# A change to a kernel

A Trainium2 kernel in raw Bass. Each change is traced through the code before it is run; then its result is given, and at the end why.

## The inputs

From the reference program:

~~~python
kernel_name = 'mk_audio_tower_d2_tok_audfeat1024_r4_10583d'
~~~

The reference program's inputs, by name, type and shape:

~~~text
x: float32 [64, 64, 256]
L0_tok_W1: float32 [1024, 256]
L0_tok_b1: float32 [256]
L0_tok_W2: float32 [256, 256]
L0_tok_b2: float32 [256]
L0_attn_w_q: float32 [256, 256]
L0_attn_w_k: float32 [256, 256]
L0_attn_w_v: float32 [256, 256]
L0_attn_w_o: float32 [256, 256]
L0_ffn_w_gate: float32 [256, 8]
L0_ffn_w_expert: float32 [256, 256]
L0_ffn_b_expert: float32 [256]
L1_attn_phazor_real: float32 [256]
L1_attn_phazor_imag: float32 [256]
L1_attn_phazor_init_real: float32 [256]
L1_attn_phazor_init_imag: float32 [256]
L1_attn_last_conv_real: float32 [256]
L1_attn_last_conv_imag: float32 [256]
L1_ffn_Wg: float32 [256, 8]
L1_ffn_W1: float32 [8, 256, 512]
L1_ffn_W2: float32 [8, 256, 512]
L1_ffn_W3: float32 [8, 512, 256]
~~~

## The kernel

This version passes the check below. Parts that the changes do not touch are left out, as marked.

~~~python
from contextlib import ExitStack
import concourse.bass as bass
from concourse import mybir
F32 = mybir.dt.float32
BF16 = mybir.dt.bfloat16
I32 = mybir.dt.int32
ALU = mybir.AluOpType
ACT = mybir.ActivationFunctionType
AX = mybir.AxisListType.X
def audio_tower_kernel(
    nc, x, W1, b1, W2, b2, w_q, w_k, w_v, w_o, w_gate, w_expert, b_expert,
    ph_re, ph_im, pi_re, pi_im, lc_re, lc_im, Wg, M1, M2, M3, out,
):
    P = 128
    B, V, T_IN = x.shape
    DM = W1.shape[1]
    CH = DM // P
# ... lines 18 to 20 left out
    TILES = NTOK // P
    TS = 4
    STEPS = TILES // TS
    SB = B // STEPS
    SN = TS * P
# ... lines 26 to 29 left out
    VW = HD + 1
# ... lines 31 to 35 left out
    EPS = 1e-5
    MAGIC = 12582912.0
    EARLY = 2 * TS
    FIRST = TILES - TS
    FULL_EARLY, FULL = ((2 * n * P - E * (P - 1) + P - 1) // P for n in (EARLY, FIRST))
# ... lines 41 to 47 left out
    HALVED = [FULL + n for n, kind in enumerate(ORDER) if kind == "T"]
# ... lines 49 to 55 left out
    xs = nc.dram_tensor("mixture_rows_in", [NTOK, DM], F32, kind="Internal").ap()
# ... lines 57 to 59 left out
    with ExitStack() as ctx:
        def sb(name, shape, dt=F32):
            return ctx.enter_context(nc.sbuf_tensor(name, shape, dt))
        def sem(name):
            return ctx.enter_context(nc.semaphore(name))
# ... lines 65 to 71 left out
        ident = sb("ident", [P, P])
# ... lines 73 to 98 left out
        H = sb("H", [P, TILES, DM])
# ... lines 100 to 102 left out
        xqT = sb("xqT", [P, CH, SN], BF16)
        oq = sb("oq", [P, TS, DM], BF16)
        oqT = sb("oqT", [P, CH, SN], BF16)
# ... lines 106 to 116 left out
        xT3 = sb("xT3", [P, CH * SN])[:]
        RT = sb("RT", [P, CH * SN])[:]
# ... lines 119 to 121 left out
        h1T = part(M1s, VX_W + STRIDE * DM, CH * SN).rearrange("p (c n) -> p c n", c=CH)
        xin = part(M3s, 0, 2 * SB * T_IN).rearrange("p (u b t) -> p u b t", u=2, b=SB)
        xr = part(M2s, 0, 2 * STRIDE * SN).rearrange("p (u r b l) -> p u r b l", u=2, r=STRIDE, b=SB)
# ... lines 125 to 127 left out
        xT = part(x1, 0, CH * SN).rearrange("p (c n) -> p c n", c=CH)
        wraw = part(KT, 0, 4 * CH * DM).rearrange("p (w n) -> p w n", w=4)
        wter = PT[:].rearrange("p a h k -> p (a h k)").bitcast(BF16).rearrange("p (w c n) -> p w c n", w=4, c=CH)
        uR = [part(ktok, u * CH * SN, CH * SN) for u in range(2)]
        uI = part(qtok, 0, CH * SN)
# ... lines 133 to 157 left out
        x4T = [m.rearrange("p (c n) -> p c n", c=CH) for m in
               [part(vtok, 0, CH * SN)] * (STEPS - 1) + [part(WT, 0, 2 * CH * SN).bitcast(F32)]]
# ... lines 160 to 167 left out
        def stats(n):
            return {k: sb(f"{k}_{n}", s) for k, s in dict(
                st=[P, TS, 6], mv=[P, TS, 2], ve=[P, TS], rstd=[P, TS], bs=[P, 2, TS], bv=[P, 2, TS], bve=[P, TS],
# ... lines 171 to 203 left out
        psum = ctx.enter_context(nc.psum_tensor("psum", [P, 8, 512], F32))
        bank = [psum[:, i, :] for i in range(8)]
        def banks(i):
            return psum[:, i:i + 2, :].rearrange("p a b -> p (a b)")
        d_w1, d_x0, d_x1, d_w2, d_b, d_att = (
            sem(n) for n in "d_w1 d_x0 d_x1 d_w2 d_b d_att".split())
        d_we, d_vec, d_moe, d_m3, d_vp = (
            sem(n) for n in "d_we d_vec d_moe d_m3 d_vp".split())
        d_xs = [sem(f"d_xs{i}") for i in range(STEPS)]
        d_fetch0, d_fetch1, d_deliver = (sem(n) for n in "d_fetch0 d_fetch1 d_deliver".split())
        v_spare_free, p_spare_rank, v_spare_hot, p_spare = (
            sem(n) for n in "v_spare_free p_spare_rank v_spare_hot p_spare".split())
        d_rows = [sem(f"d_rows{i}") for i in range(STEPS)]
        v_gate_table, v_gate_slot, p_gate_table = (
            sem(n) for n in "v_gate_table v_gate_slot p_gate_table".split())
        g_const, g_pow, g_input_im, g_turned, v_state_re, v_state_im = (
            sem(n) for n in "g_const g_pow g_input_im g_turned v_state_re v_state_im".split())
        g_decay = sem("g_decay")
        v_tile, v_dst, v_ssm_added = (sem(n) for n in "v_tile v_dst v_ssm_added".split())
        v_chain, v_ask, v_batch_in, v_xq_rows, v_batch_att, v_oq_rows = (
            sem(n) for n in "v_chain v_ask v_batch_in v_xq_rows v_batch_att v_oq_rows".split())
        v_att_added, v_norm2, v_scales, v_qk, v_less_max, v_probsT = (
            sem(n) for n in "v_att_added v_norm2 v_scales v_qk v_less_max v_probsT".split())
        v_att_rows, v_abs_sum, v_ternary, v_ssm_out, v_mask = (
            sem(n) for n in "v_att_rows v_abs_sum v_ternary v_ssm_out v_mask".split())
        v_mask2, v_slot_expert, v_exp, v_gated, v_gate_in = (
            sem(n) for n in "v_mask2 v_slot_expert v_exp v_gated v_gate_in".split())
        v_logit_gap, v_norm3_in, v_norm4_in, v_columns_read, v_hot, v_row, v_src = (
            sem(n) for n in "v_logit_gap v_norm3_in v_norm4_in v_columns_read v_hot v_row v_src".split())
        v_kept, v_ffn_added, v_ranked, v_scan_in = (sem(n) for n in "v_kept v_ffn_added v_ranked v_scan_in".split())
        v_norm1_in, v_att_scale, a_norm1, a_att_quant, a_in_quant, a_norm2 = (
            sem(n) for n in "v_norm1_in v_att_scale a_norm1 a_att_quant a_in_quant a_norm2".split())
        p_abs_sum, p_ternaryT, p_layer1, p_layer2, p_batch_in, p_xqT = (
            sem(n) for n in "p_abs_sum p_ternaryT p_layer1 p_layer2 p_batch_in p_xqT".split())
        p_qkv, p_scores, p_values, p_batch_att, p_oqT, p_proj = (
            sem(n) for n in "p_qkv p_scores p_values p_batch_att p_oqT p_proj".split())
        p_norm2T, p_expert, p_places, p_places2, p_norm3T, p_ssm_rows = (
            sem(n) for n in "p_norm2T p_expert p_places p_places2 p_norm3T p_ssm_rows".split())
        p_norm4T, p_logits, p_slotT, p_up_h, p_up_g, p_actT = (
            sem(n) for n in "p_norm4T p_logits p_slotT p_up_h p_up_g p_actT".split())
        p_down, p_table = (
            sem(n) for n in "p_down p_table".split())
        a_norm3, a_norm4, a_ternaryT, a_pad, a_hidden, a_xqT = (
            sem(n) for n in "a_norm3 a_norm4 a_ternaryT a_pad a_hidden a_xqT".split())
        a_qkv, a_exp, a_oqT, a_norm2T, a_norm3T, a_norm4T = (
            sem(n) for n in "a_qkv a_exp a_oqT a_norm2T a_norm3T a_norm4T".split())
        a_pair_gate, a_gate, a_decay, a_slotT, a_silu, a_actT = (
# ... lines 251 to 258 stand in the diff
                eng.wait_ge(s, n)
        def done(slot, lag):
# ... lines 261 to 267 stand in the diff
            i = slot - lag
            return i if 0 <= i < STEPS else None
        LAGS = range(6)
        A_LAG, B_LAG, C_LAG, D_LAG, N_LAG, S_LAG = LAGS
        SLOTS_OF_STEPS = STEPS + C_LAG
        @block.sync
        def _(sp):
            w1_v = W1.rearrange("(v s r) d -> s v r d", s=2, r=STRIDE)
            xv = x.rearrange("b v t -> v b t")
            def load_x(i):
                s_x = (d_x0, d_x1)[i % 2]
                sp.dma_start(xin[0:64, i % 2], xv[:, SB * i:SB * (i + 1), :]).then_inc(s_x, 16)
                sp.dma_start(xin[64:128, i % 2, :, 0:T_IN - STRIDE],
                             xv[:, SB * i:SB * (i + 1), STRIDE:T_IN]).then_inc(s_x, 16)
            load_x(0)
            for s in range(2):
                sp.dma_start(W1s[64 * s:64 * s + 64], w1_v[s]).then_inc(d_w1, 16)
            for n, w in enumerate((w_q, w_k, w_v, w_o)):
                sp.dma_start(wraw[:, n, :].rearrange("p (c i) -> p c i", c=CH),
                             w.rearrange("(c p) i -> p c i", p=P)).then_inc(d_att, 16)
            sp.dma_start(W2s[:], W2.rearrange("(c p) d -> p c d", p=P)).then_inc(d_w2, 16)
            load_x(1)
            sp.dma_start(WE[:, :, 0:DM], w_expert.rearrange("(c p) d -> p c d", p=P)).then_inc(d_we, 16)
            sp.dma_start(WE[:, :, DM:], w_gate.rearrange("(c p) d -> p c d", p=P)).then_inc(d_we, 16)
            sp.dma_start(Wgs[:], Wg.rearrange("(c p) d -> p c d", p=P)).then_inc(d_we, 16)
            for i in range(2, STEPS):
                sp.wait_ge(a_plane, RH)
                wait(sp, a_sorted, i - 2)
                sp.wait_ge(v_plane, (STRIDE - RH) * (i - 1))
                load_x(i)
            sp.wait_ge(g_const, 19)
            for i in range(STEPS):
                sp.wait_ge(a_qkv, TS * (i + 1))
                if i > 0:
                    sp.wait_ge(p_values, BT * i)
                for b in range(BT):
                    for t in range(TS):
                        sp.dma_start(Vx[32 * t:32 * t + 32, b, t].rearrange("k h n -> k (h n)"),
                                     vtok[32 * b:32 * b + 32, t].rearrange("k h n -> k (h n)")).then_inc(d_vp, 16)
                if i == 1:
                    sp.wait_ge(a_sorted, STEPS - 1)
                    sp.wait_ge(v_plane, (STRIDE - RH) * STEPS)
                    sp.dma_start(M3s[:], M3.rearrange("e (c p) d -> p e c d", p=P)).then_inc(d_m3, 16)
                if i == 2:
                    sp.wait_ge(p_layer1, CH * STEPS)
                    sp.dma_start(M2s[:], M2.rearrange("e (c p) h -> p e c h", p=P)).then_inc(d_moe, 16)
            sp.wait_ge(p_values, BT * STEPS)
            sp.wait_ge(p_layer2, TS * STEPS)
            sp.dma_start(M1s[:], M1.rearrange("e (c p) h -> p e c h", p=P)).then_inc(d_moe, 16)
# ... lines 317 to 323 stand in the diff
        def _(pool):
            gp = nc.gpsimd
            gp.iota(row_no[:], pattern=[[1, P]], base=0, channel_multiplier=0,
                    allow_small_or_imprecise_dtypes=True).then_inc(g_const, 1)
            for t, v in ((ident_b, 0.0), (ident, 0.0), (tri_b, 1.0), (batch_mean, 1.0 / L), (ones_e, 1.0),
                         (ones, 1.0), (ones_b, 1.0), (mhalf, -0.5), (mask2, 0.0)):
                gp.memset(t[:], v).then_inc(g_const, 1)
            gp.iota(rank_w[:], pattern=[[-1, E]], base=E, channel_multiplier=0,
                    allow_small_or_imprecise_dtypes=True).then_inc(g_const, 1)
            gp.iota(slot_no[:], pattern=[[1, SLOTS]], base=0, channel_multiplier=0,
                    allow_small_or_imprecise_dtypes=True).then_inc(g_const, 1)
            pool.wait_ge(g_const, 12)
            for t in (ident_b, ident):
                gp.affine_select(out=t[:], in_=t[:], compare_op=ALU.not_equal, fill=1.0, base=0,
                                 pattern=[[-1, P]], channel_multiplier=1).then_inc(g_const, 1)
            gp.affine_select(out=tri_b[:], in_=tri_b[:], compare_op=ALU.is_ge, fill=0.0, base=0,
                             pattern=[[1, P]], channel_multiplier=-1).then_inc(g_const, 1)
            bm = batch_mean[:].rearrange("p (a b) -> p a b", b=L)
            gp.affine_select(out=bm, in_=bm, compare_op=ALU.is_ge, fill=0.0, base=0,
                             pattern=[[-L, BT], [0, L]], channel_multiplier=1).then_inc(g_const, 1)
            pool.wait_ge(g_const, 16)
# ... lines 345 to 366 left out
            def input_im(i):
                pool.wait_ge(v_scan_in, i + 1)
                wait(pool, v_ssm_out, i)
                gp.tensor_tensor(cbl(uI), cbl(xT3), table(Wi[:]), ALU.mult).then_inc(g_input_im, 1)
            def turn_re(i):
                uRs = uR[i % 2]
# ... lines 373 to 377 left out
            for slot in range(SLOTS_OF_STEPS):
# ... lines 379 to 387 left out
                if iB is not None:
                    power(SB1["rstd"][:], SB1["ve"][:])
# ... lines 390 to 393 left out
                if iN is not None:
                    wait(pool, a_norm3, TS * iN)
                    power(SE["rstd"][:], SE["ve"][:])
# ... lines 397 to 401 left out
                if iD is not None:
                    power(SD["rstd"][:], SD["ve"][:])
# ... lines 404 to 406 left out
            def rstd_norm3(i):
                pool.wait_ge(a_norm3, TS * i)
                power(SE["rstd"][:], SE["ve"][:])
            def rstd_norm4(i):
                wait(pool, a_norm4, TS * i)
                power(SR["rstd"][:], SR["ve"][:])
# ... lines 413 to 419 left out
            power(SD["rstd"][:], SD["ve"][:])
            def fetch(j):
# ... lines 422 to 432 left out
                rows = xs[0:(EARLY if j < FULL_EARLY else FIRST) * P, :] if j < FULL else xs
                gp.indirect_dma_start(xrow[:, j % 2, :], None, rows,
# ... lines 435 to 467 left out
            for j in range(SLOTS):
                split = j - 1 in HALVED
                if split:
# ... lines 471 to 481 left out
                if split:
# ... lines 483 to 487 left out
        def _(act):
            a = nc.scalar
            def pad(i):
                act.wait_ge((d_x0, d_x1)[i % 2], 32 * (i // 2 + 1))
                a.activation(xin[64:128, i % 2, :, T_IN - STRIDE:T_IN],
                             xin[64:128, i % 2, :, T_IN - STRIDE - 1:T_IN - STRIDE].to_broadcast([64, SB, STRIDE]),
                             ACT.Copy).then_inc(a_pad, 1)
            def sort_x(i):
                act.wait_ge(a_pad, i + 1)
                if i == 0:
                    for r in range(RH):
                        a.activation(xr[:, 0, r], xin_r[:, 0, r], ACT.Copy).then_inc(a_plane, 1)
                    return
                wait(act, p_layer1, CH * (i - 1))
                a.activation(xr[:, i % 2, 0:RH], xin_r[:, i % 2, 0:RH], ACT.Copy).then_inc(a_sorted, 1)
# ... lines 503 to 520 left out
            def norm(S, i, rows, ready, signal):
                act.wait_ge(ready, i + 1)
                for t in range(TS):
                    a.activation(rows[:, t, :], H[:, TS * i + t, :], ACT.Identity, bias=S["am"][:, t:t + 1],
                                 scale=S["rstd"][:, t:t + 1]).then_inc(signal, 1)
            def att_columns(i):
                act.wait_ge(p_oqT, i + 1)
                wait(act, p_proj, TS * i)
                a.activation(oqT[:].rearrange("p c n -> p (c n)"), bank[3].bitcast(BF16), ACT.Copy).then_inc(a_oqT, 1)
            def att_quant(i):
                act.wait_ge(v_att_scale, i + 1)
                for t in range(TS):
                    r = a.activation(O[i % 2][:, t, :], O[i % 2][:, t, :], ACT.Copy, bias=MAGIC,
                                     scale=SD["s"][:, t:t + 1])
                r.then_inc(a_att_quant, 1)
            def norm2_rows(i):
                act.wait_ge(v_norm2, i + 1)
                for t in range(TS):
                    a.activation(O[i % 2][:, t, :], H[:, TS * i + t, :], ACT.Identity, bias=SD["am"][:, t:t + 1],
                                 scale=SD["rstd"][:, t:t + 1]).then_inc(a_norm2, 1)
            def norm2_columns(i):
                act.wait_ge(p_norm2T, i + 1)
                a.activation(xT.rearrange("p c n -> p (c n)"), banks(0), ACT.Copy).then_inc(a_norm2T, 1)
            def expert_rows(i, tiles=range(TS)):
                wait(act, v_ffn_added, i)
                for t in tiles:
                    act.wait_ge(p_expert, TS * i + t + 1)
                    a.activation(EO[:, t, :], bank[6 + t % 2][:, 0:DE], ACT.Copy).then_inc(a_expert, 1)
            def keys_masked(i):
                act.wait_ge(v_qk, i + 1)
                kT = ktok[:, 1, :].rearrange("p (t n k) -> p t n k", t=TS, n=DBLK)
                for h in range(2):
                    r = a.activation(KT[:, :, :, 32 * h:32 * (h + 1)], kT, ACT.Copy, scale=head_mask[:, h:h + 1])
                r.then_inc(a_k_masked, 1)
            for slot in range(SLOTS_OF_STEPS):
# ... lines 556 to 573 left out
                if together:
# ... lines 575 to 577 left out
                    for t in range(TS):
                        r = a.activation(x1[:, t, :], H[:, TS * iB + t, :], ACT.Identity, bias=nm1[:, t:t + 1],
# ... lines 580 to 588 left out
                if together:
                    act.wait_ge(v_scales, iB + 1)
                    for t in range(TS):
                        r = a.activation(x1[:, t, :], x1[:, t, :], ACT.Copy, bias=MAGIC, scale=SB1["s"][:, t:t + 1])
                    r.then_inc(a_in_quant, 1)
                def embed(i):
                    for k in range(2):
                        act.wait_ge(p_layer2, TS * i + 2 * (k + 1))
                        r = a.activation(H[:, TS * i + 2 * k:TS * i + 2 * k + 2, :].rearrange("p t d -> p (t d)"),
                                         bank[6 + k], ACT.Copy)
                    r.then_inc(a_embed, 1)
                if iA == 0:
                    embed(0)
                    for c in range(CH):
                        act.wait_ge(p_ternaryT, c + 1)
                        a.activation(WT[:, c].rearrange("p w d -> p (w d)"), bank[4 + c].bitcast(BF16), ACT.Copy
# ... lines 605 to 607 left out
                if iB is not None:
                    act.wait_ge(p_xqT, iB + 1)
                    wait(act, p_qkv, TS * iB)
                    a.activation(xqT[:].rearrange("p c n -> p (c n)"), bank[4].bitcast(BF16), ACT.Copy).then_inc(a_xqT, 1)
# ... lines 612 to 617 left out
                if iB is not None:
# ... lines 619 to 623 left out
                    for t in range(TS):
                        act.wait_ge(p_qkv, TS * iB + t + 1)
                        qk = bank[(3, 5)[t % 2]]
                        a.activation(qtok[:, t, :], qk[:, 0:DM], ACT.Copy, scale=SB1["sw"][:, 0, t:t + 1])
                        a.activation(ktok[:, 0, DM * t:DM * (t + 1)], qk[:, DM:2 * DM], ACT.Copy,
                                     scale=SB1["sw"][:, 1, t:t + 1])
                        a.activation(vtok[:, t, :, 0:HD],
                                     bank[(2, 4)[t % 2]][:, 0:DM].rearrange("p (h d) -> p h d", d=HD),
                                     ACT.Copy, scale=SB1["sw"][:, 2, t:t + 1]).then_inc(a_qkv, 1)
# ... lines 633 to 636 left out
                if iN is not None:
# ... lines 638 to 641 left out
                    wait(act, g_input_im, iN)
                    a.activation(xT3, banks(0), ACT.Copy).then_inc(a_norm3T, 1)
                if iD is not None:
                    wait(act, v_xq_rows, done(slot, B_LAG))
                    if iD >= NORM2_ACT:
                        norm2_rows(iD)
                    norm2_columns(iD)
                if iB == 3:
                    keys_masked(iB)
                if iD is not None:
                    expert_rows(iD)
                if iB is not None and not (iB == 3):
                    keys_masked(iB)
            def norm4_columns(i):
                act.wait_ge(p_norm4T, i + 1)
                wait(act, p_logits, i)
                a.activation(x4T[i].rearrange("p c n -> p (c n)"), banks(0), ACT.Copy).then_inc(a_norm4T, 1)
            def table_rows(n):
                act.wait_ge(v_hot, n + 1)
                a.activation(tables[n][:, :, :, 1, :], in_slot[n], ACT.Copy, scale=row_p[:, 0:1]).then_inc(a_part, 1)
# ... lines 662 to 673 stand in the diff
            norm4_columns(1)
            act.wait_ge(p_scores, BT * STEPS)
            norm(SE, 2, N3_of[2], v_norm3_in, a_norm3)
            norm2_rows(STEPS - 1)
            gap_exp(1, slice(0, EARLY))
            norm2_columns(STEPS - 1)
            act.wait_ge(p_norm3T, 3)
            act.wait_ge(v_state_re, 2)
            act.wait_ge(g_input_im, 2)
            a.activation(xT3, banks(4), ACT.Copy).then_inc(a_norm3T, 1)
            table_rows(0)
            expert_rows(STEPS - 1)
            def last_norm3():
                act.wait_ge(d_xs[0], 16)
                norm(SE, 3, N3_of[3], v_norm3_in, a_norm3)
            def last_norm3_columns():
                act.wait_ge(p_norm3T, STEPS)
                act.wait_ge(v_columns_read, 1)
                for c in range(CH):
                    r = a.activation(xT3[:, SN * c:SN * (c + 1)], bank[(1, 7)[c]], ACT.Copy)
# ... lines 694 to 697 left out
            def late_norm4_columns(i):
                act.wait_ge(p_norm4T, i + 1)
                act.wait_ge(p_logits, i)
                for c in range(CH):
                    r = a.activation(x4T[i][:, c, :], bank[(1, 7)[c]], ACT.Copy)
                r.then_inc(a_norm4T, 1)
            def slot_rows(j, u):
                act.wait_ge(p_slotT, j + 1)
                a.activation(xrT[:, u].rearrange("p c n -> p (c n)"), bank[0][:, 0:DM], ACT.Copy).then_inc(a_slotT, 1)
# ... lines 707 to 709 left out
            def slot_act(j, u):
                act.wait_ge(p_actT, j + 1)
                a.activation(actT[:, u].rearrange("p c n -> p (c n)"), bank[4 + u], ACT.Copy).then_inc(a_actT, 1)
            def slot_out(j):
# ... lines 714 to 721 left out
                a.activation(yrow[:, j % 4, :], bank[6][:, 0:DM], ACT.Copy, scale=gate_slot[:, COLUMN[j]:COLUMN[j] + 1]
# ... lines 723 to 759 left out
        def _(dve):
# ... lines 761 to 769 left out
            def ask(ins):
                asked[0] += 1
                ins.then_inc(v_ask, 1)
            def answered(later=0):
                dve.wait_ge(g_pow, asked[0] - later)
            def sort_x(i):
                dve.wait_ge(a_pad, i + 1)
                wait(dve, p_layer1, CH * (i - 1))
                for r in range(RH, STRIDE):
                    v.tensor_copy(xr[:, i % 2, r], xin_r[:, i % 2, r]).then_inc(v_plane, 1)
            sort_x(0)
            dve.wait_ge(g_const, 16)
            ln(v.tensor_reduce(head_sum[:], ident[:].rearrange("p (b d) -> p b d", d=HD), AX, ALU.add))
# ... lines 783 to 793 left out
            ln(v.tensor_scalar(bias3[:], hi, ident[:, 0:1], None, ALU.mult))
            own()
            ln(v.tensor_tensor(bias_rest, bias_rest, mid, ALU.subtract))
            ln(v.scalar_tensor_tensor(bias3[:], mid, ident[:, 1:2], bias3[:], ALU.mult, ALU.add))
            own()
            v.scalar_tensor_tensor(bias3[:], bias_rest, ident[:, 2:3], bias3[:], ALU.mult, ALU.add).then_inc(v_biases, 1)
# ... lines 800 to 827 left out
            ask(v.tensor_tensor(t[2], t[14], t[15], ALU.add))
# ... lines 829 to 884 left out
            def norm_stats(S, rows, written=None):
                read = []
                for t_ in range(TS):
                    if written is not None and t_ < TS - 1:
                        own(written[t_])
                    elif written is not None:
                        dve.wait_ge(*written[t_])
                    read.append(ln(v.bn_stats(S["st"][:, t_, :], rows(t_))))
                for t_ in range(TS):
                    own(read[t_])
                    ln(v.bn_aggr(S["mv"][:, t_, :], S["st"][:, t_, :]))
                own()
            def ask_rstd(S):
                ask(v.tensor_scalar(S["ve"][:], S["mv"][:, :, 1], EPS, None, ALU.add))
            def minus_mean(S, signal):
                v.scalar_tensor_tensor(S["am"][:], S["mv"][:, :, 0], -1.0, S["rstd"][:], ALU.mult, ALU.mult
                                       ).then_inc(signal, 1)
            def scales(S, rows, weights, signal, later=0):
                ln(v.tensor_reduce(S["am"][:], rows, AX, ALU.max, apply_absolute_value=True))
                answered(later)
                own()
                ln(v.tensor_tensor(S["am"][:], S["am"][:], S["rsb"][:], ALU.mult))
                own()
                ln(v.tensor_scalar(S["sa"][:], S["am"][:], 1e-5, 1.0 / 127.0, ALU.max, ALU.mult))
                own()
                inverse = ln(v.reciprocal(S["s"][:], S["sa"][:]))
                for n_, (w_, extra) in enumerate(weights):
                    ln(v.tensor_scalar(S["sw"][:, n_, :], S["sa"][:], wm[:, w_:w_ + 1], extra, ALU.mult, ALU.mult))
                own(inverse)
                v.tensor_tensor(S["s"][:], S["s"][:], S["rsb"][:], ALU.mult).then_inc(signal, 1)
# ... lines 915 to 978 left out
            def expert_part(i, tiles):
                return [ln(v.scalar_tensor_tensor(H[:, TS * i + t_, :], EO[:, t_, 0:DM], rg[:, 5, t_:t_ + 1],
                                                  H[:, TS * i + t_, :], ALU.mult, ALU.add)) for t_ in tiles]
            def expert_sum(i, added=()):
                added = list(added) + expert_part(i, range(len(added), TS - 1))
                t_ = TS - 1
                v.scalar_tensor_tensor(H[:, TS * i + t_, :], EO[:, t_, 0:DM], rg[:, 5, t_:t_ + 1], H[:, TS * i + t_, :],
                                       ALU.mult, ALU.add).then_inc(v_ffn_added, 1)
                norm_stats(SE, lambda t_: H[:, TS * i + t_, :], added + [(v_ffn_added, i + 1)])
# ... lines 988 to 994 left out
            def state_re_in(i):
                uRs = uR[i % 2]
                dve.wait_ge(a_norm3T, i + 1)
                wait(dve, p_ssm_rows, i - 1)
# ... lines 999 to 1003 left out
            def state_re_scan(i):
                uRs = uR[i % 2]
# ... lines 1006 to 1012 left out
                    dve.wait_ge(v_columns_read, i - 1)
                for c in range(CH):
                    ln(v.tensor_scalar(cbl(uI)[:, c, :, 0], cbl(uI)[:, c, :, 0], t[19][:, c:c + 1], None, ALU.add))
                own()
                v.tensor_tensor_scan(uI, RT, uI, 0.0, ALU.mult, ALU.add).then_inc(v_state_im, 1)
            def state_turn(i):
                uRs = uR[i % 2]
                if i < 2:
                    dve.wait_ge(g_turned, 2 * (i + 1))
                else:
                    state_angle(i)
                state_sum(i)
            def state_angle(i):
                uRs = uR[i % 2]
                dve.wait_ge(v_state_re, i + 1)
                ln(v.tensor_tensor(cbl(uRs), cbl(uRs), tab(CT[:, :, 0:L]), ALU.mult))
                dve.wait_ge(v_state_im, i + 1)
                ln(v.tensor_tensor(cbl(uI), cbl(uI), tab(ST[:, :, 0:L]), ALU.mult))
                own()
            def state_sum(i):
                uRs = uR[i % 2]
# ... lines 1034 to 1039 stand in the diff
                    h_ = hh[:, w * n_:w * (n_ + 1)]
                    r = v.tensor_tensor(h_, h_, r_, ALU.add)
                r.then_inc(v_ssm_added, 1)
                dve.wait_ge(v_ssm_added, i + 1)
                norm_stats(S, lambda t_: H[:, TS * i + t_, :])
                ask_rstd(S)
            def att_stats(i):
                norm_stats(SD, lambda t_: O[i % 2][:, t_, :])
                mean, var = SD["mv"][:, :, 0], SD["mv"][:, :, 1]
                ln(v.tensor_copy(SD["bs"][:, 0, :], mean))
                ln(v.tensor_tensor(SD["st"][:, :, 0], mean, mean, ALU.mult))
                own()
                v.tensor_tensor(SD["bs"][:, 1, :], SD["st"][:, :, 0], var, ALU.add).then_inc(v_batch_att, 1)
            def att_center(i, inputs=False):
                dve.wait_ge(p_batch_att, i + 1)
                copied = ln(v.tensor_copy(SD["bv"][:].rearrange("p a t -> p (a t)"), bank[3][:, 0:2 * TS]))
                mu, e2 = SD["bv"][:, 0, :], SD["bv"][:, 1, :]
                if inputs:
                    answered()
                    once = ln(v.tensor_tensor(SB1["bs"][:, 1, :], SB1["mv"][:, :, 1], SB1["rstd"][:], ALU.mult))
                own(copied)
# ... lines 1061 to 1067 left out
                if inputs:
                    v.scalar_tensor_tensor(nm1[:], SB1["mv"][:, :, 0], -1.0, SB1["rstd"][:], ALU.mult, ALU.mult
                                           ).then_inc(v_norm1_in, 1)
                own(var)
                ask(v.tensor_scalar(SD["bve"][:], e2, 0.0, EPS, ALU.max, ALU.add))
                for t_ in range(TS):
                    ln(v.tensor_scalar(O[i % 2][:, t_, :], O[i % 2][:, t_, :], mu[:, t_:t_ + 1], None, ALU.subtract))
# ... lines 1075 to 1078 left out
            def att_added(i):
                added = []
                for t_ in range(TS):
                    dve.wait_ge(p_proj, TS * i + 2 * (t_ // 2) + 2)
                    hrow = H[:, TS * i + t_, :]
                    r = v.scalar_tensor_tensor(hrow, bank[6 + t_ // 2][:, DM * (t_ % 2):DM * (t_ % 2 + 1)],
                                               SD["sw"][:, 0, t_:t_ + 1], hrow, ALU.mult, ALU.add)
                    if t_ < TS - 1:
                        added.append(ln(r))
                r.then_inc(v_att_added, 1)
                norm_stats(SD, lambda t_: H[:, TS * i + t_, :], added + [(v_att_added, i + 1)])
                ask_rstd(SD)
            def att_norm2(i):
                answered()
                if i >= NORM2_ACT:
                    minus_mean(SD, v_norm2)
                    return
                for t_ in range(TS):
                    r = v.tensor_scalar(O[i % 2][:, t_, :], H[:, TS * i + t_, :], SD["mv"][:, t_, 0:1],
                                        SD["rstd"][:, t_:t_ + 1], ALU.subtract, ALU.mult)
                r.then_inc(v_norm2, 1)
            def in_stats(i):
                dve.wait_ge(a_embed, i + 1)
                norm_stats(SB1, lambda t_: H[:, TS * i + t_, :])
# ... lines 1103 to 1111 left out
            def att_rows(i):
                dve.wait_ge(p_values, BT * (i + 1))
                wait(dve, p_norm2T, i - 1)
                HB = NH // 4
                rows = [bank[2 + k][:, 0:HB * TS * VW].rearrange("p (h t n) -> p h t n", h=HB, t=TS)
                        for k in range(4)]
                recs = [rec[:, :, HB * k:HB * (k + 1)].rearrange("p t (h a) -> p h t a", a=1) for k in range(4)]
                sums = [ln(v.reciprocal(recs[k], rows[k][:, :, :, HD:VW])) for k in range(4)]
                for k in range(4):
                    own(sums[k])
                    r = v.tensor_tensor(O[i % 2][:, :, HB * HD * k:HB * HD * (k + 1)].rearrange("p t (h d) -> p h t d", d=HD),
                                        rows[k][:, :, :, 0:HD], recs[k].to_broadcast([P, HB, TS, HD]), ALU.mult)
                r.then_inc(v_att_rows, 1)
                dve.wait_ge(v_att_rows, i + 1)
            for slot in range(SLOTS_OF_STEPS):
# ... lines 1127 to 1129 left out
                if iB is not None:
                    if iB < 2:
                        in_stats(iB)
                    def batch_var():
                        answered()
                        ln(v.tensor_tensor(SB1["bs"][:, 1, :], SB1["mv"][:, :, 1], SB1["rstd"][:], ALU.mult))
# ... lines 1136 to 1154 left out
                if iB is not None:
                    if not together:
                        mean, r_ = SB1["mv"][:, :, 0], SB1["rstd"]
                        for t_ in range(TS):
                            ln(v.tensor_scalar(x1[:, t_, :], H[:, TS * iB + t_, :], mean[:, t_:t_ + 1],
                                               r_[:, t_:t_ + 1], ALU.subtract, ALU.mult))
                    dve.wait_ge(p_batch_in, iB + 1)
                    ask(v.tensor_scalar(SB1["bve"][:], bank[2][:, 0:TS], EPS, None, ALU.add))
# ... lines 1163 to 1167 left out
                    if not together:
                        dve.wait_ge(v_scales, iB + 1)
                        for t_ in range(TS):
                            ln(v.tensor_scalar(x1[:, t_, :], x1[:, t_, :], SB1["s"][:, t_:t_ + 1], MAGIC,
# ... lines 1172 to 1247 left out
            def whole(out, counts, half, rows=P):
                own(ln(v.tensor_scalar(out, counts, half, rows * MAGIC, ALU.add, ALU.add)))
                own(ln(v.tensor_scalar(out, out, rows * MAGIC, 1.0 / rows, ALU.subtract, ALU.mult)))
            def first_slots(counts, n, ts):
# ... lines 1252 to 1286 left out
                rows = row_in_slot(0, n)
# ... lines 1288 to 1290 left out
                own(rows)
# ... lines 1292 to 1492 left out
            ssm_added(0, SR, [banks(4)])
# ... lines 1494 to 1498 left out
            ssm_added(1, SR, [banks(4)])
# ... lines 1500 to 1606 left out
            with dve.Fori(0, REST // 2) as t_:
                slot_gate(2 * t_ + FULL + 1, 0)
                slot_gate(2 * t_ + FULL + 2, 1)
        @block.tensor
        def _(pe):
            mm = nc.tensor.matmul
            tr = nc.tensor.transpose
            def keep_busy(n, z):
                for _ in range(n):
                    mm(z, ident_b[:], bias3[:].rearrange("p a d -> p (a d)"), start=True, stop=True)
            def layer1(i, c, lo=0, hi=STRIDE):
# ... lines 1618 to 1622 left out
                for n, r in list(enumerate(order))[lo:hi]:
                    if c == 0 and r >= RH:
                        pe.wait_ge(v_plane, (STRIDE - RH) * i + r - RH + 1)
                    elif c == 0 and i == 0:
                        pe.wait_ge(a_plane, r + 1)
                    elif c == 0 and r == 0:
                        pe.wait_ge(a_sorted, i)
                    last = mm(bank[6 + c], W1s[:, r, P * c:P * (c + 1)],
# ... lines 1631 to 1634 left out
            def layer2(i):
                pe.wait_ge(a_hidden, CH * (i + 1))
                if i == 0:
                    pe.wait_ge(d_w2, 16)
                    pe.wait_ge(v_biases, 1)
                for t in range(TS):
                    z = bank[6 + t // 2][:, DM * (t % 2):DM * (t % 2 + 1)]
                    for c in range(CH):
                        mm(z, h1T[:, c, P * t:P * (t + 1)], W2s[:, c, :], start=(c == 0), stop=False)
                    mm(z, ones_b[:], bias3[:, 0, :], start=False, stop=True).then_inc(p_layer2, 1)
            def scores(i, slot, batches):
# ... lines 1646 to 1648 left out
                for b in batches:
                    wait(pe, v_less_max, BT * i + b - 1)
                    for n in range(DBLK):
                        for t in range(TS):
                            last = mm(bank[b % 2][32 * t:32 * t + 32, 64 * n:64 * n + 64],
                                      QT[32 * b:32 * b + 32, t, n, :], KT[32 * b:32 * b + 32, t, n, :],
                                      start=True, stop=True)
                    last.then_inc(p_scores, 1)
            def values(i, slot, batches):
                pe.wait_ge(d_vp, 16 * BT * TS * (i + 1))
                if slot < STEPS:
                    pe.wait_ge(a_xqT, slot)
                    pe.wait_ge(v_xq_rows, slot)
                    wait(pe, a_oqT, done(slot, D_LAG))
                else:
                    wait(pe, a_qkv, TS * done(slot, B_LAG))
                pe.wait_ge(v_probsT, BT * i + batches[-1] + 1)
                for h in range(NH):
                    w = TS * VW
                    for b in batches:
                        last = mm(bank[2 + h // 4][32 * b:32 * b + 32, w * (h % 4):w * (h % 4 + 1)],
                                  PT[:, b % 2, h, :], Vx[:, b, :, h, :], start=True, stop=True)
                last.then_inc(p_values, len(batches))
            def state_rows(i, z):
                pe.wait_ge(v_ssm_out, i + 1)
                for t in range(TS):
# ... lines 1675 to 1680 stand in the diff
                    pe.wait_ge(a_norm3, TS * i + t + 1)
                    for c in range(CH):
                        last = tr(z[c][:, P * t:P * (t + 1)], N3_of[i][:, t, P * c:P * (c + 1)], ident[:])
                last.then_inc(p_norm3T, 1)
            def norm4_columns(i, z):
                for t in range(TS):
                    pe.wait_ge(a_norm4, TS * i + t + 1)
                    for c in range(CH):
                        last = tr(z[c][:, P * t:P * (t + 1)], X4[i][:, t, P * c:P * (c + 1)], ident[:])
                last.then_inc(p_norm4T, 1)
            def logits(i, z):
                pe.wait_ge(a_norm4T, i + 1)
                for t in range(TS):
                    for c in range(CH):
                        last = mm(z[:, E * t:E * (t + 1)], x4T[i][:, c, P * t:P * (t + 1)],
                                  Wgs[:, c, :], start=(c == 0), stop=(c == CH - 1))
                last.then_inc(p_logits, 1)
            def places0(i, to):
                pe.wait_ge(v_mask, i + 1)
                mk = mask_b[:]
                z = to[:, 0:TS * E].rearrange("p (t e) -> p t e", e=E)
                here = TS * i
                mm(z, tri_b[:], mk[:, here:here + TS, :], start=True, stop=False)
                for n in range(here):
                    mm(z, ones_b[:], mk[:, n:n + 1, :].to_broadcast([P, TS, E]), start=False, stop=False)
                for t in range(TS - 1):
                    last = mm(z[:, t + 1:TS, :], ones_b[:], mk[:, here + t:here + t + 1, :].to_broadcast([P, TS - 1 - t, E]),
                              start=False, stop=(t == TS - 2))
                last.then_inc(p_places, 1)
            def att_mean(i):
                pe.wait_ge(v_batch_att, i + 1)
                mm(bank[3][:, 0:2 * TS], batch_mean[:], SD["bs"][:].rearrange("p a t -> p (a t)"),
                   start=True, stop=True).then_inc(p_batch_att, 1)
            def att_columns(i):
                pe.wait_ge(v_oq_rows, i + 1)
                for c in range(CH):
                    for t in range(TS):
                        last = tr(bank[3].bitcast(BF16)[:, SN * c + P * t:SN * c + P * (t + 1)],
                                  oq[:, t, P * c:P * (c + 1)], ident_b[:])
                last.then_inc(p_oqT, 1)
            def att_proj(i):
                pe.wait_ge(a_oqT, i + 1)
                for t in range(TS):
                    for c in range(CH):
                        last = mm(bank[6 + t // 2][:, DM * (t % 2):DM * (t % 2 + 1)], oqT[:, c, P * t:P * (t + 1)],
                                  WT[:, c, 3, :], start=(c == 0), stop=(c == CH - 1))
                    last.then_inc(p_proj, 1)
            def norm2_columns(i):
                pe.wait_ge(v_norm2, i + 1)
                for t in range(TS):
                    if i >= NORM2_ACT:
                        pe.wait_ge(a_norm2, TS * (i - NORM2_ACT) + t + 1)
                    for c in range(CH):
                        last = tr(bank[c][:, P * t:P * (t + 1)], O[i % 2][:, t, P * c:P * (c + 1)], ident[:])
                last.then_inc(p_norm2T, 1)
            def expert_rows(i, tiles=range(TS)):
                pe.wait_ge(a_norm2T, i + 1)
                pe.wait_ge(v_att_added, i + 1)
                for t in tiles:
                    wait(pe, a_expert, TS * i + t - 1)
                    z = bank[6 + t % 2]
                    mm(z[:, 0:DE], xT[:, 0, P * t:P * (t + 1)], WE[:, 0, :], start=True, stop=False)
                    mm(z[:, 0:DM], ones_b[:], bias3[:, 1, :], start=False, stop=False)
                    mm(z[:, 0:DE], xT[:, 1, P * t:P * (t + 1)], WE[:, 1, :], start=False, stop=True
                       ).then_inc(p_expert, 1)
            def batch_mean_in(i, slot):
                pe.wait_ge(v_batch_in, i + 1)
                wait(pe, v_att_rows, done(slot - 1, C_LAG))
                mm(bank[2][:, 0:TS], batch_mean[:], SB1["bs"][:, 0, :], start=True, stop=True).then_inc(p_batch_in, 1)
            def in_columns(i):
# ... lines 1751 to 1753 left out
                for c in range(CH):
                    for t in range(TS):
                        last = tr(bank[4].bitcast(BF16)[:, SN * c + P * t:SN * c + P * (t + 1)],
                                  xq[:, t, P * c:P * (c + 1)], ident_b[:])
                last.then_inc(p_xqT, 1)
            def qkv(i, slot):
# ... lines 1760 to 1765 left out
                for t in range(TS):
                    wait(pe, a_qkv, TS * i + t - 1)
                    for c in range(CH):
                        mm(bank[(3, 5)[t % 2]], xqT[:, c, P * t:P * (t + 1)],
                           WT[:, c, 0:2, :].rearrange("p w d -> p (w d)"), start=(c == 0), stop=(c == CH - 1))
                    for c in range(CH):
                        last = mm(bank[(2, 4)[t % 2]][:, 0:DM], xqT[:, c, P * t:P * (t + 1)],
# ... lines 1773 to 1776 left out
            for _ in range(52):
                mm(bank[2][:, 0:P], ones_b[:], ones_b[:], start=True, stop=True)
# ... lines 1779 to 1781 left out
            mm(bank[2][:, 0:4], ones[:], wsum[:], start=True, stop=True).then_inc(p_abs_sum, 1)
# ... lines 1783 to 1883 left out
            def places2(n, lo, hi, counted, z):
# ... lines 1885 to 1887 left out
                mm(zt, tri_b[:], mask2[:, lo:lo + w, :], start=True, stop=False)
                for t in range(lo + w - 1):
                    here = max(t + 1, lo)
                    last = mm(zt[:, here - lo:w, :], ones_b[:], mask2[:, t:t + 1, :].to_broadcast([P, lo + w - here, E]),
                              start=False, stop=(t == lo + w - 2))
                last.then_inc(p_places2, 1)
            def slot_tables(n, tiles, width, z):
                pe.wait_ge(a_part, n + 1)
                pe.wait_ge(v_tile, n + 1)
                for t in range(tiles):
                    pe.wait_ge(v_row, (STEPS - 1 if n == 2 else 0) + t // TS + 1)
                    for k in range(2):
                        last = mm(z[:, 0:2 * width], in_row[t // TS][:, k, t % TS, :],
                                  tables[n][:, k, t].rearrange("p w a -> p (w a)"),
                                  start=(t == 0 and k == 0), stop=(t == tiles - 1 and k == 1))
                last.then_inc(p_table, 1)
            def gate_columns(n, tiles, width, z):
                pe.wait_ge(v_gate_table, n + 1)
                for t in range(tiles):
                    for k in range(2):
                        last = mm(z[:, 0:3 * width], in_row[t // TS][:, k, t % TS, :],
                                  gate_table[n][:, k, t].rearrange("p w a -> p (w a)"),
                                  start=(t == 0 and k == 0), stop=(t == tiles - 1 and k == 1))
                last.then_inc(p_gate_table, 1)
            def spare_ranks(z):
                pe.wait_ge(v_src, 3)
                pe.wait_ge(v_spare_free, 1)
                mm(z, tri_b[:], spare_free, start=True, stop=True).then_inc(p_spare_rank, 1)
            def spare_rows(z):
                pe.wait_ge(v_gate_slot, 3)
                pe.wait_ge(v_spare_hot, 1)
                for e in range(E):
                    r = mm(z[:, e:e + 1], spare_hot[:, e, :], spare_no[:], start=True, stop=True)
# ... lines 1921 to 1927 stand in the diff
            pe.wait_ge(v_ssm_added, 1)
# ... lines 1929 to 1935 stand in the diff
            keep_busy(4, bank[2])
            logits(0, bank[2])
            keep_busy(12, bank[7])
            att_columns(last)
            norm4_columns(1, bank[0:2])
            pe.wait_ge(v_kept, 3)
# ... lines 1942 to 1947 stand in the diff
            norm2_columns(last)
            pe.wait_ge(v_att_added, STEPS)
            keep_busy(4, bank[6])
            expert_rows(last, range(0, 1))
            keep_busy(4, bank[7])
            slot_tables(0, EARLY, FULL_EARLY, bank[3])
            expert_rows(last, range(1, TS))
            pe.wait_ge(a_norm2T, STEPS)
            pe.wait_ge(a_norm3T, 3)
            pe.wait_ge(v_slot_expert, 1)
            pe.wait_ge(d_moe, 32)
            pe.wait_ge(d_m3, 16)
            slot_in = (d_fetch0, d_fetch1)
            def slot_rows(j, u, loads):
                pe.wait_ge(slot_in[u], loads)
                if isinstance(j, int) and j == 0:
                    pe.wait_ge(a_norm4T, 2)
                else:
                    pe.wait_ge(a_slotT, j)
                for c in range(CH):
                    last = tr(bank[0][:, P * c:P * (c + 1)], xrow[:, u, P * c:P * (c + 1)], ident[:])
# ... lines 1969 to 1975 left out
            def slot_up(j, u):
                parts = experts(j)
                pe.wait_ge(a_slotT, j + 1)
                for w, z, signal in ((M1s, bank[2], p_up_h), (M2s, bank[3], p_up_g)):
                    for c in range(CH):
                        for rows, e in parts:
                            last = mm(z[rows, :], xrT[:, u, c, rows], w[:, e, c, :].rearrange("p a h -> p (a h)"),
                                      start=(c == 0), stop=(c == CH - 1))
                    last.then_inc(signal, 1)
            def slot_act(j, u):
# ... lines 1986 to 1988 left out
                for c in range(HC):
                    last = tr(bank[4 + u][:, P * c:P * (c + 1)], sil[:, u, P * c:P * (c + 1)], ident[:])
                last.then_inc(p_actT, 1)
            def slot_down(j, u):
# ... lines 1993 to 1996 left out
                for c in range(HC):
                    for rows, e in parts:
                        last = mm(bank[6][rows, 0:DM], actT[:, u, c, rows], M3s[:, e, c, :].rearrange("p a d -> p (a d)"),
# ... lines 2000 to 2013 left out
            def behind_up(j):
                if j == 0:
                    pe.wait_ge(v_gate_slot, 1)
                    pe.wait_ge(a_expert, TS * STEPS)
                    state_rows(2, late)
                if j == 1:
                    pe.wait_ge(v_ssm_added, 3)
# ... lines 2021 to 2030 left out
                if j == 8:
                    pe.wait_ge(v_src, 2)
                    state_rows(3, late)
                if j == 10:
                    pe.wait_ge(v_ssm_added, STEPS)
# ... lines 2036 to 2097 left out
~~~

## The check

Each version is built for the chip and then run in the instruction-level simulator with its race detector on. The run must end, and the outputs must be finite and agree with the reference within bounds. A version can fail by a data race, a semaphore race, a deadlock, NaN or inf, wrong values, a read of memory that it has not written, or a refusal by the build. The simulator fills memory that was never written with NaN and refuses most reads of bytes that still belong to an earlier tile.

## Change 1, to the kernel above

~~~diff
--- before.py
+++ after.py
@@ -251,8 +251,8 @@
             sem(n) for n in "a_pair_gate a_gate a_decay a_slotT a_silu a_actT".split())
         a_slot_out, a_embed, a_expert, a_k_masked, a_part = (
             sem(n) for n in "a_slot_out a_embed a_expert a_k_masked a_part".split())
-        a_sorted, v_biases, a_plane, v_plane = (
-            sem(n) for n in "a_sorted v_biases a_plane v_plane".split())
+        a_sorted, v_biases, a_plane, v_plane, a_ssm_rows = (
+            sem(n) for n in "a_sorted v_biases a_plane v_plane a_ssm_rows".split())
         block = ctx.enter_context(nc.Block())
         def wait(eng, s, n):
             if n > 0:
@@ -261,7 +261,7 @@
             return max(0, min(STEPS, slot - lag + 1))
         def together_of(i):
             return i - (D_LAG - B_LAG) + 1
-        NORM2_ACT = 2
+        NORM2_ACT = 1
         def delivered(j):
             return 16 * (j + 1 + sum(h <= j for h in HALVED))
         def step_of(slot, lag):
@@ -317,7 +317,10 @@
             for i in range(STEPS):
                 sp.wait_ge(a_norm4, TS * (i + 1))
                 sp.dma_start(xs_tiles[:, TS * i:TS * (i + 1), :], X4[i]).then_inc(d_xs[i], 16)
-                sp.wait_ge(v_ssm_added, i + 1)
+                if i < 2:
+                    sp.wait_ge(a_ssm_rows, i + 1)
+                else:
+                    sp.wait_ge(v_ssm_added, i + 1)
                 sp.dma_start(out_tiles[:, TS * i:TS * (i + 1), :], H[:, TS * i:TS * (i + 1), :]).then_inc(d_rows[i], 16)
             sp.wait_ge(d_deliver, delivered(SLOTS - 1))
         @block.gpsimd
@@ -662,12 +665,20 @@
             def gap_exp(n, ts):
                 act.wait_ge(v_logit_gap, n)
                 a.activation(rs[:, 4, ts], rs[:, 3, ts], ACT.Exp).then_inc(a_pair_gate, 1)
+            def ssm_rows(i):
+                act.wait_ge(v_ssm_added, i + 1)
+                a.activation(H[:, TS * i:TS * (i + 1), :].rearrange("p t d -> p (t d)"), banks(4), ACT.Copy
+                             ).then_inc(a_ssm_rows, 1)
+            ssm_rows(0)
             gate_exp(2)
             act.wait_ge(v_probsT, BT * STEPS)
+            act.wait_ge(a_ssm_rows, 1)
             norm(SR, 0, X4[0], v_norm4_in, a_norm4)
             act.wait_ge(d_vp, 16 * BT * TS * STEPS)
             norm4_columns(0)
+            ssm_rows(1)
             att_quant(STEPS - 1)
+            act.wait_ge(a_ssm_rows, 2)
             act.wait_ge(p_values, BT * STEPS)
             norm(SR, 1, X4[1], v_norm4_in, a_norm4)
             att_columns(STEPS - 1)
@@ -1034,6 +1045,12 @@
                 v.tensor_tensor(uRs, uRs, uI, ALU.add).then_inc(v_ssm_out, 1)
             def ssm_added(i, S, rows):
                 dve.wait_ge(p_ssm_rows, i + 1)
+                if i < 2:
+                    norm_stats(S, lambda t_: bank[4 + t_ // 2][:, DM * (t_ % 2):DM * (t_ % 2 + 1)])
+                    v.tensor_scalar(S["ve"][:], S["mv"][:, :, 1], EPS, None, ALU.add).then_inc(v_ssm_added, 1)
+                    dve.wait_ge(v_ssm_added, i + 1)
+                    ask(v.tensor_scalar(S["ve"][:], S["ve"][:], 1.0, None, ALU.mult))
+                    return
                 hh = H[:, TS * i:TS * (i + 1), :].rearrange("p t d -> p (t d)")
                 w = TS * DM // len(rows)
                 for n_, r_ in enumerate(rows):
@@ -1675,6 +1692,19 @@
                     for c in range(CH):
                         last = tr(z[t // 2][:, DM * (t % 2) + P * c:DM * (t % 2) + P * (c + 1)],
                                   uR[i % 2][:, SN * c + P * t:SN * c + P * (t + 1)], ident[:])
+                last.then_inc(p_ssm_rows, 1)
+            def state_added(i, z):
+                def rows(t):
+                    return z[t // 2][:, DM * (t % 2):DM * (t % 2 + 1)]
+                for k in range(2):
+                    for t in (k, k + 2):
+                        mm(rows(t), ident[:], H[:, TS * i + t, :], start=True, stop=False)
+                    if k == 0:
+                        pe.wait_ge(v_ssm_out, i + 1)
+                    for t in (k, k + 2):
+                        for c in range(CH):
+                            last = mm(rows(t)[:, P * c:P * (c + 1)], uR[i % 2][:, SN * c + P * t:SN * c + P * (t + 1)],
+                                      ident[:], start=False, stop=(c == CH - 1))
                 last.then_inc(p_ssm_rows, 1)
             def norm3_columns(i, z):
                 for t in range(TS):
@@ -1921,7 +1951,8 @@
                 r.then_inc(p_spare, 1)
             last = STEPS - 1
             pe.wait_ge(v_att_rows, STEPS)
-            state_rows(0, bank[4:6])
+            pe.wait_ge(v_ffn_added, 1)
+            state_added(0, bank[4:6])
             att_mean(last)
             pe.wait_ge(a_expert, TS * last)
             keep_busy(10, bank[2])
@@ -1929,7 +1960,8 @@
             keep_busy(10, bank[2])
             places0(2, bank[6])
             pe.wait_ge(v_ssm_added, 1)
-            state_rows(1, bank[4:6])
+            pe.wait_ge(a_ssm_rows, 1)
+            state_added(1, bank[4:6])
             pe.wait_ge(a_norm3T, 2)
             pe.wait_ge(a_norm2T, last)
             norm4_columns(0, bank[0:2])
@@ -1942,6 +1974,7 @@
             att_proj(last)
             logits(1, bank[2][:, E * TS:])
             pe.wait_ge(v_ssm_added, 2)
+            pe.wait_ge(a_ssm_rows, 2)
             keep_busy(8, bank[4])
             norm3_columns(2, bank[4:6])
             places2(0, 0, EARLY, 1, bank[2])
~~~

### Trace

1. The hunks, in order.
   - Semaphore `a_ssm_rows` is added.
   - `NORM2_ACT` goes from 2 to 1, so step 1 of norm2 moves to ACT (O[1], SD["am"], `a_norm2`).
   - SP's output DMA waits on `a_ssm_rows` for i<2.
   - ACT gains `ssm_rows(i)`: banks 4 and 5 are copied to H, with waits before each norm4.
   - DVE `ssm_added` for i<2 takes its statistics from banks 4 and 5 and no longer writes H.
   - PE gains `state_added`, which adds H and the state in PSUM.
   - PE call sites use it for steps 0 and 1, with waits on `v_ffn_added` and `a_ssm_rows`.

2. `NORM2_ACT = 1`: do the counts agree? ACT's loop has D_LAG 3 and six slots, so iD is 0, 1, 2 at slots 3, 4, 5, and step 3 runs in the tail. `norm2_rows` runs for 1, 2, 3, four `a_norm2` each. PE waits `TS * (i - NORM2_ACT) + t + 1`: 1..4 for step 1, 5..8 for step 2, 9..12 for step 3. They match. `minus_mean(SD, v_norm2)` still gives one increment per step.

3. Does ACT's new wait at slot 4 form a cycle? It waits `v_norm2` 2. The next call, `norm2_columns(1)`, already waited `p_norm2T` 2, and PE produces that only after `v_norm2` 2. The dependency is not new.

4. Does O[1] race? ACT writes O[1] after `v_norm2`, which follows DVE's own earlier uses. PE reads it after `a_norm2`. Step 3's `att_rows` waits `p_norm2T` 2 before overwriting it. That closes O. SD["am"] is read by ACT for step 1 and rewritten by DVE in `scales` for step 2. `att_center(2)` first waits `p_batch_att` 3, and PE's `norm2_columns(1)` waits on `a_norm2`; if `att_mean(2)` follows that call on PE, the order holds. The loop lines are left out. The tail shows `att_mean(last)` following the loop in the same relation for step 2.

5. `state_added`, accumulation bits. With CH=2 and DM=256, rows(0) and rows(1) are halves of bank 4, rows(2) and rows(3) halves of bank 5. Pass k=0 starts t=0 and t=2, one in each bank, and finishes both with two accumulating matmuls of 128 columns. Pass k=1 then starts t=1 and t=3. Does that start destroy t=0? The Trainium skill's PSUM page says that a first matmul clears bits over the bank, not data, and t=0 has no accumulation left. Had both halves been started first, the sums would have been lost; the (k, k+2) order avoids it. `stop` falls only on c=1, whose 128 columns are half of the group; `places0` likewise stops on a subset of its columns, and the page gives the last flag no effect.

6. Values and operands: `mm(rows(t), ident[:], H[...])` yields H. `mm(..., uR slice, ident)` yields the transposed state, as `tr` did. All operands are in SBUF and serve as F32, N is 256 or 128, and each output fits one bank. The sum is H plus state, as before.

7. Who wrote H before PE reads it? Step 0 is covered by `pe.wait_ge(v_ffn_added, 1)`. Step 1 has no explicit `v_ffn_added` wait at its own site, and its first matmuls precede the `v_ssm_out` wait. Before it stands `pe.wait_ge(a_expert, TS * last)`, which is 12. ACT's `expert_rows(2)` does `wait(act, v_ffn_added, 2)` before increments 9 to 12. So 12 implies that `expert_sum(1)` finished H for step 1. Closed transitively.

8. Banks 4 and 5 are now written before the `v_ssm_out` wait. For step 0, `pe.wait_ge(v_att_rows, STEPS)` covers the DVE reads of banks 2 to 5. For step 1, `v_ssm_added` 1 covers DVE's reads and `a_ssm_rows` 1 covers ACT's. Before `keep_busy(8, bank[4])`, both are waited at 2. Nothing between writes those banks: `att_columns` uses bank 3, `norm4_columns` banks 0 and 1, and `att_proj` banks 6 and 7.

9. DVE and ACT on the same banks: `norm_stats` ends with `own()`, then a `tensor_scalar` increments `v_ssm_added`. ACT waits `v_ssm_added` i+1, so DVE has finished reading the banks. ACT reading two banks in one copy matches the existing `banks(0)` copies. Each bn_stats has one PSUM input of 256 columns, which is legal.

10. S["ve"] is written, then `dve.wait_ge(v_ssm_added, i + 1)`, then `ask` multiplies it by 1.0. The self wait orders the read, and `v_ask` gains one increment per call as before, so Pool's count is unchanged.

11. H consumers: ACT writes H after PE's reads (`p_ssm_rows`, then DVE, then `v_ssm_added`) and after DVE's earlier norm3 reads. `norm(SR, 0..1)` stands behind `a_ssm_rows` 1 and 2. SP's store waits the same counts. uR[0] is reused at step 2 only after `wait(dve, p_ssm_rows, i - 1)`, which is 1.

12. Deadlock on ACT? `ssm_rows(0)` now precedes `gate_exp(2)`. It needs PE's `state_added(0)`, which comes before `att_mean(last)` and whose printed waits do not need `gate_exp(2)`. It also needs DVE to reach `ssm_added(0)` without `a_gate` for step 2; those DVE lines are left out. `ssm_rows(1)` precedes `att_quant(3)`. PE issues `state_added(1)` before `att_columns(last)`, so PE does not need `att_quant`. DVE must reach `ssm_added(1)` before waiting on `a_att_quant` 4; only five lines lie between the two calls, and they are left out. PE's `norm4_columns(0)` comes after `state_added(1)`, and ACT's comes before `ssm_rows(1)`, so that pair advances. No printed line makes a cycle.

13. Weighing: no printed line yields a fault. The riskiest new access is PE's read of H step 1, closed by `pe.wait_ge(a_expert, TS * last)` through ACT's `v_ffn_added` wait. The accumulation order is safe. The remaining doubt is a deadlock in DVE's unprinted order, then the SD["am"] reuse. The forecast is a pass.

Verdict before the run: it passes the check (chance of passing: 75 in 100).

### Result

The version passed the check.

## Why change 1 passed

A near version failed with a data race:

~~~text
PsumBankConflict: PSUM bank conflict (core 0): Activation READ(psum) and the earlier DVE READ(psum) both use PSUM bank 4, partitions 0-31, and nothing orders them: the earlier instruction is DVE instruction #494 and engine Activation is only synchronized with DVE instructions through #478.
Prior Instruction I-2276 : DVE BNStats out=[dt.float32@st_in_set+6:[[24, 128], [1, 6]]] in=[dt.float32@psum_set+2304:[[4096, 128], [1, 256]]]  update:S[v_chain]++1
Current Instruction I-962 : ACT Activation wait:S[p_ssm_rows]>=1 out=[dt.float32@H_set:[[4096, 128], [1, 1024]]] in=[dt.float32@psum_set+2048:[[4096, 128], [1, 1024]], 0, 1, 0] func=ActivationFunctionType.Copy  update:S[a_ssm_rows]++1
~~~

From that version to this one:

~~~diff
--- before.py
+++ after.py
@@ -667,5 +667,5 @@
                 a.activation(rs[:, 4, ts], rs[:, 3, ts], ACT.Exp).then_inc(a_pair_gate, 1)
             def ssm_rows(i):
-                act.wait_ge(p_ssm_rows, i + 1)
+                act.wait_ge(v_ssm_added, i + 1)
                 a.activation(H[:, TS * i:TS * (i + 1), :].rearrange("p t d -> p (t d)"), banks(4), ACT.Copy
                              ).then_inc(a_ssm_rows, 1)
~~~

After `state_added`, two engines read banks 4 and 5: DVE takes its statistics from them in `ssm_added`, and ACT copies `banks(4)` into H in `ssm_rows`. That sharing is where the near version broke.

In the near version ACT waited only for `p_ssm_rows`. PE's finish then released both readers, with no order between them. The message names the pair: BNStats I-2276 reads `psum_set+2304`, the second half of bank 4, while ACT copy I-962 waits on `S[p_ssm_rows]>=1` and reads 1024 columns from `psum_set+2048`. ACT was synchronized with DVE only through #478, and the BNStats is #494.

Here `act.wait_ge(v_ssm_added, i + 1)` stands before the copy. `v_ssm_added` is raised by the `tensor_scalar` that follows `norm_stats`, which ends in `own()`, so the bank reads are over.

The rule is that two engines on one bank and quadrant need an order even when both only read. The message reports this for a read against a read, and the Trainium skill's page on PSUM says such a pair raises a collision error on trn2. This kernel on a chip: not run. The other direction is closed by `pe.wait_ge(a_ssm_rows, 1)` before `state_added(1)`.

The trace in hindsight. The forecast was right. Step 9 decided it: it put ACT's copy behind `v_ssm_added`, the very wait that the near version lacked. Step 13 nevertheless named the read of H for step 1 as the riskiest access.

One statement is false. Step 1 says "with waits before each norm4"; the diff adds them before the norm4 of steps 0 and 1 only, while SP's `a_norm4` waits show that norm4 covers every step.

Step 4 rested on a guess about the left-out loop order for SD["am"], and step 12 on left-out DVE lines. In the simulator the run settles both doubts: no deadlock arose and no race was reported.

To carry over. When a change makes a second engine read a PSUM bank that another engine also reads after the same matmul, check that the second waits on the first reader's completion and not only on the matmul's, because two unordered reads of one bank and quadrant conflict too.
